# End of the kernel: the last block's staging split between two engines, and its reciprocal standard deviation from a ScalarE square root with one correction step

A Trainium2 kernel in raw Bass, reviewed for correctness before it was run.

## The reference

~~~python
import numpy as np
import jax
import jax.numpy as jnp
def _softmax(x, axis=-1):
    return jax.nn.softmax(x, axis=axis)
def _gelu(x):
    return jax.nn.gelu(x, approximate=True)
def _silu(x):
    return jax.nn.silu(x)
def _sigmoid(x):
    return jax.nn.sigmoid(x)
def _layernorm(x, axis=-1, eps=1e-05):
    m = jnp.mean(x, axis=axis, keepdims=True)
    v = jnp.var(x, axis=axis, keepdims=True)
    return (x - m) / jnp.sqrt(v + eps)
def _scatter_add(tgt, idx, src, axis=0):
    return tgt.at[idx].add(src)
def _segment_sum(src, seg, n):
    return jax.ops.segment_sum(src, seg, n)
kernel_name = 'mk_gnn_resnorm_d1_gnn_r8_602edb'
def setup_inputs(seed: int=0):
    np.random.seed(seed)
    _w = jnp.asarray
    def _rec_inputs():
        import jax
        import jax.numpy as jnp
        _gk = jax.random.key(seed)
        x = -0.0003713 + 1 * jax.random.normal(jax.random.fold_in(_gk, 1), (6250, 128), jnp.float32)
        _s = jax.random.randint(jax.random.fold_in(_gk, 2), (50000,), 0, 6250, jnp.int32)
        _d = jax.random.randint(jax.random.fold_in(_gk, 3), (50000,), 0, 6250, jnp.int32)
        _loop = jnp.arange(6250, dtype=jnp.int32)
        src = jnp.concatenate([_s, _d, _loop])
        dst = jnp.concatenate([_d, _s, _loop])
        _o = jnp.argsort(dst, stable=True)
        src = src[_o]
        dst = dst[_o]
        edge_attr_64 = 0.000102155 + 1.00015 * jax.random.normal(jax.random.fold_in(_gk, 11), (106250, 64), jnp.float32)
        edge_weight = jax.random.uniform(jax.random.fold_in(_gk, 13), (106250,), jnp.float32, 0.0, 0.999999)
        return (x, src, dst, edge_attr_64, edge_weight)
    x, src, dst, edge_attr_64, edge_weight = _rec_inputs()
    def _L0_gnn_setup():
        import jax, jax.numpy as jnp
        import numpy as np
        N_NODES = 12500
        N_EDGES = 62500
        IN_CH = 128
        EDGE_CH = 64
        def _glorot(key, shape):
            fan_in, fan_out = (shape[0], shape[1])
            lim = (6.0 / (fan_in + fan_out)) ** 0.5
            return jax.random.uniform(key, shape, jnp.float32, -lim, lim)
        key = jax.random.key(seed)
        ks = jax.random.split(key, 14)
        x = jax.random.normal(ks[0], (N_NODES, IN_CH), jnp.float32)
        edge_index = jax.random.randint(ks[1], (2, N_EDGES), 0, N_NODES, jnp.int64)
        edge_attr = jax.random.normal(ks[2], (N_EDGES, EDGE_CH), jnp.float32)
        timestamps = jax.random.uniform(ks[3], (N_EDGES,), jnp.float32)
        We1 = _glorot(ks[4], (EDGE_CH, 2 * EDGE_CH))
        be1 = jnp.zeros((2 * EDGE_CH,), jnp.float32)
        We2 = _glorot(ks[5], (2 * EDGE_CH, IN_CH))
        be2 = jnp.zeros((IN_CH,), jnp.float32)
        Wt = _glorot(ks[6], (1, IN_CH))
        bt = jnp.zeros((IN_CH,), jnp.float32)
        Wn1 = _glorot(ks[7], (2 * IN_CH, IN_CH))
        bn1 = jnp.zeros((IN_CH,), jnp.float32)
        Wn2 = _glorot(ks[8], (IN_CH, IN_CH))
        bn2 = jnp.zeros((IN_CH,), jnp.float32)
        return {'x': x, 'edge_index': edge_index, 'edge_attr': edge_attr, 'timestamps': timestamps, 'We1': We1, 'be1': be1, 'We2': We2, 'be2': be2, 'Wt': Wt, 'bt': bt, 'Wn1': Wn1, 'bn1': bn1, 'Wn2': Wn2, 'bn2': bn2}
    _L0_gnn_all = _L0_gnn_setup()
    _L0_gnn_in = {k: v for k, v in _L0_gnn_all.items() if k in ('We1', 'be1', 'We2', 'be2', 'Wt', 'bt', 'Wn1', 'bn1', 'Wn2', 'bn2')}
    del _L0_gnn_all
    return {'x': x, 'src': src, 'dst': dst, 'edge_attr_64': edge_attr_64, 'edge_weight': edge_weight, 'L0_gnn_We1': _L0_gnn_in['We1'], 'L0_gnn_be1': _L0_gnn_in['be1'], 'L0_gnn_We2': _L0_gnn_in['We2'], 'L0_gnn_be2': _L0_gnn_in['be2'], 'L0_gnn_Wt': _L0_gnn_in['Wt'], 'L0_gnn_bt': _L0_gnn_in['bt'], 'L0_gnn_Wn1': _L0_gnn_in['Wn1'], 'L0_gnn_bn1': _L0_gnn_in['bn1'], 'L0_gnn_Wn2': _L0_gnn_in['Wn2'], 'L0_gnn_bn2': _L0_gnn_in['bn2']}
def reference(x, src, dst, edge_attr_64, edge_weight, L0_gnn_We1, L0_gnn_be1, L0_gnn_We2, L0_gnn_be2, L0_gnn_Wt, L0_gnn_bt, L0_gnn_Wn1, L0_gnn_bn1, L0_gnn_Wn2, L0_gnn_bn2):
    import jax
    import jax.numpy as jnp
    def _L0_gnn_ref(x, edge_index, edge_attr, timestamps, We1, be1, We2, be2, Wt, bt, Wn1, bn1, Wn2, bn2):
        import jax, jax.numpy as jnp
        import numpy as np
        N_NODES = 12500
        N_EDGES = 62500
        IN_CH = 128
        EDGE_CH = 64
        def _glorot(key, shape):
            fan_in, fan_out = (shape[0], shape[1])
            lim = (6.0 / (fan_in + fan_out)) ** 0.5
            return jax.random.uniform(key, shape, jnp.float32, -lim, lim)
        ts = timestamps[:, None]
        ef = jax.nn.relu(edge_attr @ We1 + be1) @ We2 + be2
        tw = jax.nn.sigmoid(ts @ Wt + bt)
        ef = ef * tw
        row, col = (edge_index[0], edge_index[1])
        combined = jnp.concatenate([x[row], ef], axis=1)
        msg = jax.nn.relu(combined @ Wn1 + bn1) @ Wn2 + bn2
        out = jax.ops.segment_sum(msg, col, num_segments=x.shape[0])
        return out + x
    edge_index = jnp.stack([src, dst])
    x = _layernorm(x + _L0_gnn_ref(x, edge_index, edge_attr_64, edge_weight, L0_gnn_We1, L0_gnn_be1, L0_gnn_We2, L0_gnn_be2, L0_gnn_Wt, L0_gnn_bt, L0_gnn_Wn1, L0_gnn_bn1, L0_gnn_Wn2, L0_gnn_bn2), axis=-1)
    return x
_drawn_inputs = setup_inputs
def setup_inputs(seed=0):
    import zlib
    import numpy as np
    out = dict(_drawn_inputs(seed))
    spreads = {'L0_gnn_be1': (0.0, 0.1),
     'L0_gnn_be2': (0.0, 0.1),
     'L0_gnn_bt': (0.0, 0.678),
     'L0_gnn_bn1': (0.0, 0.1),
     'L0_gnn_bn2': (0.0, 0.1)}
    factors = {'edge_weight': 8.0, 'L0_gnn_Wt': 7.903}
    for name, (base, spread) in spreads.items():
        noise = np.random.default_rng([zlib.crc32(name.encode()), seed]).standard_normal(out[name].shape)
        drawn = base * np.exp(spread * noise) if base else spread * noise
        out[name] = jnp.asarray(drawn.astype(out[name].dtype))
    for name, factor in factors.items():
        out[name] = (out[name] * factor).astype(out[name].dtype)
    return out
~~~

## The kernel before

This version passed the check below.

Parts that the change does not touch are left out, as marked.

~~~python
from contextlib import ExitStack
import concourse.bass as bass
from concourse import mybir
ALU = mybir.AluOpType
ACT = mybir.ActivationFunctionType
AX_X = mybir.AxisListType.X
F32 = mybir.dt.float32
BF16 = mybir.dt.bfloat16
I32 = mybir.dt.int32
DVE_ENGINE = mybir.EngineType.DVE
PE_ENGINE = mybir.EngineType.PE
ACT_ENGINE = mybir.EngineType.Activation
SP_ENGINE = mybir.EngineType.SP
P = 128
TILES = 4
GE = TILES * P
SG = 4
SE = SG * GE
W = 64
EPS = 1e-5
NEWTON = 3
NEWTON_START = 0x5f375a86
RSTD_STEPS = 3 + 3 * NEWTON
BT = 4
XCH = 2
RING = 4
PAIR = 2
PE2 = PAIR * GE
EF_LAG, MSG_LAG, H_LAG, SUM_LAG, ADD_LAG, SUPER_LAG = 1, 2, 3, 3, 4, 6
RAW, RAW_BEFORE = 8, 4
ORDER = [0, 2, 1, 3]
SRC_AT = 7
W1, IDS = W + 1, 13
PART = (6, PAIR * TILES - 6)
CLOSE_FROM = 20
FETCH_ROWS, FETCH_STEPS = 13, 10
FETCHED = list(range(17, 98, FETCH_STEPS))
ACT_ROWS, ACT_STEPS, ACT_FROM = 6, 22, 10
ACT_FETCHED = list(range(ACT_FROM + ACT_STEPS, 100, ACT_STEPS))
def gnn_kernel(nc, x, src, dst, edge_attr, edge_weight, We1, be1, We2, be2, Wt, bt, Wn1, bn1, Wn2, bn2, out):
    N, C = x.shape
    E, F = edge_attr.shape
    SUPERS = 1 + E // SE
    G = SUPERS * SG
    SHARED = SUPERS * SE - E
    PAIRS = G // PAIR
    BODY = 4
    SLOTS = PAIR * BODY
    TURNS = SUPERS // 2
    SPAN_TABLES = 4
    SUFFIX_STEPS = next(n for n in range(16) if 1 << n >= SUPERS)
    STEPS = PAIRS + SUPER_LAG - 1
    ROWS = [P, G - P]
    BN = BT * P
    FULL = N // BN
    LAST = N - FULL * BN
    BLOCKS = [(P, BT)] * FULL + [(LAST, 1)]
    CHUNKS = FULL // XCH
    JOBS = BLOCKS + [(P, BT)] * RAW_BEFORE
    ZERO = -(-(N + W) // len(BLOCKS))
    assert C == P and F == 64 and E % SE and SUPERS % 2 == 0 and P < G <= 2 * P
    assert FULL % XCH == 0 and 0 < LAST <= P and 0 < SHARED <= GE
    assert TILES * C == BT * C and BT * C == BN and RAW == 2 * SG == SLOTS and RAW_BEFORE == SG
    table = nc.dram_tensor("node_table", (N, C), F32).ap()
    spans_dram = nc.dram_tensor("spans_dram", (G, 2), I32).ap()
    with ExitStack() as ctx:
        def sb(name, shape, dt=F32):
            return ctx.enter_context(nc.sbuf_tensor(name, shape, dt))
        def psum(name, shape):
            return ctx.enter_context(nc.psum_tensor(name, shape, F32))
        def sem(name):
            return ctx.enter_context(nc.semaphore(name))
        ident = sb("ident", [P, P])
        window_ids = sb("window_ids", [P, W])
        split_ids = sb("split_ids", [P, W1 // IDS, IDS + 1])
        we1 = sb("we1", [P, C])
        we2 = sb("we2", [P, C])
        wn1 = sb("wn1", [P, 2, C])
        wn2 = sb("wn2", [P, C])
        be1_c, be2_c, wt_c, bt_c = (sb(n, [P, 1]) for n in ("be1_c", "be2_c", "wt_c", "bt_c"))
        bn1_all = sb("bn1_all", [P, C])
        bn2_all = sb("bn2_all", [P, C])
        x_sb = sb("x_sb", [P, len(BLOCKS), BT * C])
        staged_own = sb("staged_own", [P, 3, BT * C])
        raw_own = sb("raw_own", [P, RAW - RAW_BEFORE, GE])
        acc = sb("acc", [P, 2, N + W])
        sums, counts = acc[:, 0, :], acc[:, 1, :]
        zero_c = sb("zero_c", [P, 1])
        src_rows = sb("src_rows", [P, 2, GE], I32)
        dst_rows = sb("dst_rows", [P, 2, GE], I32)
        span_f = sb("span_f", [P, 2, 2])
        span_i = sb("span_i", [P, 2, 2], I32)
        src_e = sb("src_e", [P, G, TILES], I32)
        raw_e = sb("raw_e", [P, RAW, TILES], I32)
        dst_e = sb("dst_e", [P, G, TILES])
        dst_more = sb("dst_more", [P, TILES])
        spans = sb("spans", [1, G, 2], I32)
        widths = sb("widths", [1, G])
        widest = sb("widest", [1, SUPERS], I32)
        widest_all = sb("widest_all", [1, 1], I32)
        least_from = sb("least_from", [1, 2, 2 * SUPERS])
        lowest = sb("lowest", [1, SUPERS], I32)
        ea = [sb(f"ea{i}", [P, SG, TILES * F]) for i in range(2)]
        ew = [sb(f"ew{i}", [P, SG, GE]) for i in range(2)]
# ... lines 105 to 122 left out
        xT = efw[:, :, :].rearrange("p a (b t n) -> p (a b) t n", b=2, t=BT)
        staged_sums, staged_counts = staged_own[:, 0, :], staged_own[:, 1, :]
        y_rows = staged_own[:, 2, :].rearrange("p (t c) -> p t c", c=C)
        psH = psum("psH", [P, 2, GE])
# ... lines 127 to 155 left out
        y_out = sem("y_out")
        ident_ready, zero_ready, window_ids_ready, tables_zero = (
            sem(n) for n in ("ident_ready", "zero_ready", "window_ids_ready", "tables_zero"))
        xT_ps, xT_ready, table_ps, table_ready = (sem(n) for n in ("xT_ps", "xT_ready", "table_ps", "table_ready"))
        raw_xT_ps, raw_xT_ready, raw_ps, raw_ready = (
# ... lines 161 to 164 left out
            sem(n) for n in ("src_ps", "dst_ps", "src_e_ready", "dst_e_ready"))
        span_found, span_ready, spans_ready = (sem(n) for n in ("span_found", "span_ready", "spans_ready"))
        eaT_ps, eaT_ready, h1_ps, h1_ready, tw_ready = (
            sem(n) for n in ("eaT_ps", "eaT_ready", "h1_ps", "h1_ready", "tw_ready"))
        ef_ps, efw_ready, msg_ps, pre_ready, h_ready = (
            sem(n) for n in ("ef_ps", "efw_ready", "msg_ps", "pre_ready", "h_ready"))
        onehot_ready, hits_ready, last_counted = (sem(n) for n in ("onehot_ready", "hits_ready", "last_counted"))
        sum_ps, sums_ready, acc_added, y_copied = (
            sem(n) for n in ("sum_ps", "sums_ready", "acc_added", "y_copied"))
        last_pre, last_h = sem("last_pre"), sem("last_h")
        more_first, more_onehot, more_moved, more_hits, more_counted, more_sum, more_added = (
            sem(n) for n in ("more_first", "more_onehot", "more_moved", "more_hits", "more_counted", "more_sum",
                             "more_added"))
        staged, lowest_step, mean_var_ready = sem("staged"), sem("lowest_step"), sem("mean_var_ready")
        end_ps, end_y = sem("end_ps"), sem("end_y")
        mean_var = sb("mean_var", [P, BT + 1, 2])
        var, half, rstd, shift = (sb(n, [P, BT + 1]) for n in ("var", "half", "rstd", "shift"))
        bits = sb("bits", [P, BT + 1], I32)
        class Room:
            def __init__(self, name, rows, n, at, free, bank, sums, counts, y, x_at):
                self.rows, self.bank, self.sums, self.counts, self.y, self.x_at = rows, bank, sums, counts, y, x_at
                self.at = at
                self.stats = sb(f"{name}_stats", [rows, n, 6])
                self.y_ps, self.y_ready, self.stats_ready, self.moments_ready = (
                    sem(f"{name}_{what}") for what in ("y_ps", "y_ready", "stats_ready", "moments_ready"))
                self.rstd_step, self.shift_ready, self.y_done = (
                    sem(f"{name}_{what}") for what in ("rstd_step", "shift_ready", "y_done"))
                self.free = free
        def tiled(a):
            return a.rearrange("p (t c) -> p t c", c=C)
        full = Room("full", P, BT, at=slice(0, BT), free=1, bank=psM[:, 0, :], sums=staged_sums, counts=staged_counts, y=y_rows,
                    x_at=lambda b, t, n: x_sb[:, bass.ds(b, 1), t * C:(t + n) * C]
                    .rearrange("p a (t c) -> p (a t) c", c=C))
        last = Room("last", LAST, 1, at=slice(BT, BT + 1), free=0, bank=psE[:, 0, :], sums=sums[:, FULL * BN:N], counts=counts[:, FULL * BN:N],
                    y=tiled(x_sb[0:LAST, FULL, 0:C]), x_at=lambda b, t, n: tiled(x_sb[0:LAST, FULL, t * C:(t + n) * C]))
        block = ctx.enter_context(nc.Block())
        def by_block(a):
            return a[0:FULL * BN].rearrange("(b p t) c -> p b (t c)", p=P, t=BT), a[FULL * BN:N]
        x_blocks, x_last = by_block(x)
        out_blocks, out_last = by_block(out)
# ... lines 205 to 261 left out
        STAGE, TILE, Y, SCALE, ROWS_AT = 0, 1, 3, 0, 1
# ... lines 263 to 301 left out
        N_WEIGHTS = len(loads_act) + len(loads_sp)
        @block.sync
        def _(sp):
# ... lines 305 to 357 left out
            def fetch_rows(n):
# ... lines 359 to 367 left out
                for part, row in zip(parts, rows):
                    sp.dma_start(fetched[part:part + 1, f % 2, :], table[bass.ds(row, 1), :])\
                        .then_inc(rows_in[f % 2], 16)
            for n in range(BODY, PAIRS):
# ... lines 372 to 375 left out
                fetch_rows(n)
                sp.wait_ge(tw_ready, n - BODY + 1)
                load_weights_of(n)
            sp.wait_ge(last.y_done, 1)
            sp.dma_start(out_last, x_sb[0:LAST, FULL, 0:C]).then_inc(y_out, 16)
        @block.gpsimd
        def _(pool):
            pool.memset(ident[:, :], 0.0).then_inc(ident_ready, 1)
            pool.wait_ge(ident_ready, 1)
            pool.affine_select(out=ident[:, :], in_=ident[:, :], compare_op=ALU.not_equal, fill=1.0,
                               base=0, pattern=[[-1, P]], channel_multiplier=1).then_inc(ident_ready, 1)
            pool.iota(window_ids[:, :], pattern=[[1, W]], base=0, channel_multiplier=0,
                      allow_small_or_imprecise_dtypes=True).then_inc(window_ids_ready, 1)
            pool.iota(split_ids[:, :, :], pattern=[[IDS, W1 // IDS], [1, IDS + 1]], base=0, channel_multiplier=0,
                      allow_small_or_imprecise_dtypes=True).then_inc(window_ids_ready, 1)
            pool.memset(zero_c[:, :], 0.0).then_inc(zero_ready, 1)
            def gather_rows(to, rows, index, landed, by=16):
                pool.indirect_dma_start(to, None, rows, bass.IndirectOffsetOnAxis(index, 0)).then_inc(landed, by)
            for g in range(RAW):
                if g % 2 == 0 and g <= SG:
                    pool.wait_ge(raw_e_in[g // 2], 16)
                for t in range(TILES):
                    gather_rows(raw_rows[g][:, t * C:(t + 1) * C], x, raw_e[:, g, ORDER[t]:ORDER[t] + 1], raw_in[g])
            pool.wait_ge(src_e_ready, 2)
            wait_table(pool)
            for p in range(RAW // PAIR, PAIRS):
                if p >= CLOSE_FROM:
                    pool.wait_ge(pre_ready, p - 1)
                    pool.nop(nofuse=True)
                elif p >= RAW // PAIR + BODY:
                    pool.wait_ge(pre_ready, p - (BODY - 1))
                    pool.nop(nofuse=True)
                for q in range(PAIR):
                    for t in range(TILES):
                        if p in FETCHED + ACT_FETCHED and q * TILES + t == PAIR * TILES - 1:
                            continue
                        if p < PAIRS - 1:
                            landed = gather_in[p % BODY][0 if q * TILES + t < PART[0] else 1]
                        else:
                            landed = last_gather_in[0 if q == 0 else 1 + t]
                        gather_rows(gathered[:, p % BODY * PAIR + q, t * C:(t + 1) * C], table,
                                    src_e[:, p * PAIR + q, t:t + 1], landed,
                                    32 if p in FETCHED + ACT_FETCHED and q * TILES + t == PAIR * TILES - 2 else 16)
        @block.scalar
        def _(act):
            for to, of in loads_first:
                act.dma_start(to, of).then_inc(wn1_in, 16)
            for to, of in loads_act:
                act.dma_start(to, of).then_inc(weights_in, 16)
            act.wait_ge(zero_ready, 1)
            nc.scalar.activation(shift[:, 0:1], zero_c[:, :], ACT.Sigmoid).then_inc(full.y_done, 1)
            def zero_counts(b):
                at = slice(b * ZERO, min(N + W, (b + 1) * ZERO))
                nc.scalar.activation(counts[:, at], zero_c[:, :].to_broadcast([P, at.stop - at.start]), ACT.Copy)\
                    .then_inc(tables_zero, 1)
            for b, (rows, n) in enumerate(JOBS):
                act.wait_ge(xT_ps, b + 1)
                wait(act, table_ps, b - (RING - 1))
                nc.scalar.activation(xT[:, b % RING, 0:n, 0:rows],
                                     xT_banks[b % 2].rearrange("p (t n) -> p t n", t=BT)[:, 0:n, 0:rows],
                                     ACT.Copy).then_inc(xT_ready, 1)
                if b < len(BLOCKS):
                    zero_counts(b)
            act.wait_ge(weights_in, 16 * N_WEIGHTS)
            blocks = count_blocks(act, "act_blocks")
            act_staged = count_blocks(act, "act_staged")
            def copy_sums(g, k):
                act.wait_ge(sum_ps, g + 1)
                nc.scalar.activation(found[:, k % BODY, :, 0, :], pair_sums, ACT.Copy).then_inc(sums_ready, 1)
            def place_rows(p):
                act.wait_ge(pre_ready, p - (BODY - 1))
                to = gathered[:, p % BODY * PAIR + PAIR - 1, (TILES - 1) * C:TILES * C]
                if p in FETCHED:
                    f = FETCHED.index(p)
                    act.wait_ge(rows_in[f % 2], (f // 2 + 1) * (16 * P))
                    nc.scalar.activation(to, fetched[:, f % 2, :], ACT.Copy).then_inc(placed, 1)
                else:
                    f = ACT_FETCHED.index(p)
                    act.wait_ge(act_rows_in[f % 2], (f // 2 + 1) * (16 * P))
                    nc.scalar.activation(to, act_fetched[:, f % 2, :], ACT.Copy).then_inc(act_placed, 1)
            def fetch_rows(s):
                f, at = divmod(s - ACT_FROM, ACT_STEPS)
# ... lines 458 to 478 left out
            def copy_raw(n):
                act.wait_ge(raw_xT_ps, n + 1)
                nc.scalar.activation(raw_xT, raw_bank, ACT.Copy).then_inc(raw_xT_ready, 1)
            def step(i, k):
                s = i * BODY + k
# ... lines 484 to 498 left out
                if live(i, k, 0):
                    act.wait_ge(eaT_ps, s + 1)
                    nc.scalar.activation(eaT[:, k % 2, :], psT[:, :], ACT.Copy).then_inc(eaT_ready, 1)
                if s < RAW - RAW_BEFORE - 1:
                    copy_raw(s)
# ... lines 504 to 519 left out
            def weigh(s):
                act.wait_ge(ew_in[s % BODY], s // BODY * 16 + 16)
                wait(act, efw_ready, s - 1)
                nc.scalar.activation(
                    tw[:, s % 2, :].rearrange("c (o i m) -> c o i m", o=2, i=2),
                    ew[s // 2 % 2][:, s % 2 * PAIR:(s % 2 + 1) * PAIR, :]
                    .rearrange("c q (p i o) -> c o i (q p)", i=2, o=2),
                    ACT.Sigmoid, bias=bt_c[:, :], scale=wt_c[:, :]).then_inc(tw_ready, 1)
            def relu_h1(s):
                act.wait_ge(h1_ps, s + 1)
                nc.scalar.activation(h1[:, s % 2, :], psH[:, :, :].rearrange("p r e -> p (r e)"), ACT.Relu,
                                     bias=be1_c[:, :]).then_inc(h1_ready, 1)
            def copy_tiles(t):
                nc.scalar.activation(y_rows[:, t:t + 2, :].rearrange("p t c -> p (t c)"), y_ps, ACT.Copy)\
                    .then_inc(y_copied, 1)
            def make_rows(room, b, tiles):
                act.wait_ge(room.shift_ready, b + 1)
                act.nop(nofuse=True)
                for t in tiles:
                    nc.scalar.activation(room.x_at(b, t, 1).rearrange("p a c -> p (a c)"), room.y[:, t, :],
                                         ACT.Identity, bias=shift[:, t:t + 1], scale=rstd[:, t:t + 1])\
                        .then_inc(room.y_done, 1)
            def make_block(b):
                make_rows(full, b, range(BT))
                store_block(b)
            def store_block(b):
                act.wait_ge(full.y_done, b * BT + (BT + full.free))
                act.dma_start(out_blocks[:, bass.ds(b, 1), :], x_sb[:, bass.ds(b, 1), :]).then_inc(y_out, 16)
            def stage(b):
                for to, of in ((staged_counts, counts), (staged_sums, sums)):
                    nc.scalar.activation(to.rearrange("c (t p) -> c t p", t=BT),
                                         of[:, bass.ds(b * BN, BN)].rearrange("c (p t) -> c t p", t=BT), ACT.Copy)\
                        .then_inc(staged, 1)
            def finish(i, k):
                if k == STAGE and 1 <= i <= TURNS:
                    low["before"] = low.get("now")
                if k == STAGE and 1 <= i < TURNS:
                    act.wait_ge(acc_added, (i * BODY - ADD_LAG + 1) * PAIR)
                    low["now"] = lowest_of(ACT_ENGINE, i)
                    finish_one(act, act_staged, low["now"], stage, True)
                if k == ROWS_AT and 2 <= i <= TURNS:
                    finish_one(act, blocks, low["before"], make_block, True)
            low = {}
            straight_line(act, step, finish)
            b = act.snap(blocks, min_val=0, max_val=FULL)
            with act.If(b < FULL):
                b = act.snap(blocks, min_val=0, max_val=FULL - 1)
                make_rows(full, b, range(BT // 2))
                store_block(b)
                with act.If(b < FULL - 1):
                    with act.Fori(b + 1, FULL) as b:
                        make_block(b)
            act.wait_ge(y_out, 16 * (FULL + 1))
        @block.tensor
        def _(pe):
            def transpose_ids(a, b):
                rows = ids_f[0:ROWS[b], a, b, :].rearrange("g (p j) -> g j p", j=TILES)
                for q, j in enumerate(ORDER):
                    mm = nc.tensor.transpose(ids_banks[a][b][:, q * P:q * P + ROWS[b]], rows[:, j, :],
                                             ident[0:ROWS[b], 0:ROWS[b]])
                mm.then_inc((src_ps, dst_ps)[a], 1)
            def transpose_x(b):
                rows, n = JOBS[b]
# ... lines 583 to 643 left out
            def node_tiles(b, t):
                if t == 0:
                    pe.wait_ge(staged, b * 2 + 2)
                    pe.nop(nofuse=True)
                for q in range(2):
                    mm = multiply_tile(P, full, slice((t + q) * P, (t + q + 1) * P), y_ps[:, q * C:(q + 1) * C])
                if t + 2 == BT:
                    mm.then_inc(full.y_ps, 1)
            def add_up_both(to, k, q, t):
                hot = onehot[:, (k - SUM_LAG) % 2, :, 0:W].rearrange("p (a t) w -> p t a w", a=PAIR)[:, t, :, :]
# ... lines 654 to 748 left out
            def multiply_counts():
# ... lines 750 to 752 left out
                with pe.If(b < FULL):
                    b = pe.snap(blocks, min_val=0, max_val=FULL - 1)
                    pe.wait_ge(staged, b * 2 + 1)
                    pe.nop(nofuse=True)
                    for t in range(BT):
# ... lines 758 to 778 left out
            def finish_all(b):
                pe.wait_ge(staged, b * 2 + 2)
                pe.nop(nofuse=True)
                for q in range(BT):
                    at = slice(q * P, (q + 1) * P)
                    mm = multiply_tile(P, full, at, full.bank[:, at])
                mm.then_inc(full.y_ps, 1)
            def end():
                if checked[PE_ENGINE]:
                    multiply_counts()
                pe.wait_ge(last_pre, 1 + TILES)
                pe.wait_ge(acc_added, G)
                nc.tensor.matmul(last.bank[0:LAST, 0:C], sums[:, FULL * BN:N], wn2[:, :], start=False, stop=True)\
                    .then_inc(last.y_ps, 1)
                b = pe.snap(blocks, min_val=0, max_val=FULL)
                with pe.If(b < FULL):
                    b = pe.snap(blocks, min_val=0, max_val=FULL - 1)
                    pe.wait_ge(staged, b * 2 + 2)
                    pe.nop(nofuse=True)
                    for t in range(BT):
                        nc.tensor.matmul(end_banks[t], staged_sums[:, t * P:(t + 1) * P], wn2[:, :],
                                         start=False, stop=True).then_inc(end_ps if t < BT - 1 else full.y_ps, 1)
                    with pe.If(b < FULL - 1):
                        with pe.Fori(b + 1, FULL) as b:
                            finish_all(b)
            low = {}
            main_loop(pe, PE_ENGINE, step, finish, end, {})
        @block.vector
        def _(dve):
            def cast(a, rows, b, done):
                nc.vector.tensor_copy(ids_f[0:ROWS[b], a, b, :], rows[0:ROWS[b], b, :]).then_inc(done, 1)
            def spread(ids, a, b, ready):
                nc.vector.tensor_copy(ids[:, b * P:b * P + ROWS[b], :].rearrange("p g q -> p q g"),
                                      ids_banks[a][b].rearrange("p (q g) -> p q g", q=TILES)[:, :, 0:ROWS[b]])\
                    .then_inc(ready, 1)
            def find_spans(b):
# ... lines 815 to 817 left out
            def move_ids(b):
                nc.vector.tensor_scalar(ids_f[0:ROWS[b], 1, b, :], ids_f[0:ROWS[b], 1, b, :],
                                        span_f[0:ROWS[b], b, 0:1], None, ALU.subtract).then_inc(dst_shifted, 1)
            def add_bias(to, bank):
                rows, n = to.shape[0], to.shape[1] // C
                return nc.vector.tensor_tensor(
                    tiled(to), tiled(bank[0:rows, 0:n * C]),
                    bn1_all[0:rows, :].rearrange("p (a c) -> p a c", a=1).to_broadcast([rows, n, C]), ALU.add)
            def add_bias_of(b):
                rows, n = JOBS[b]
# ... lines 828 to 850 left out
            def ids_part(b):
# ... lines 852 to 865 left out
                if b == 14:
# ... lines 867 to 871 left out
                    nc.vector.memset(ids_f[0:1, 1, 0, 0:SHARED], -1.0).then_inc(dst_moved, 2)
            nc.vector.memset(sums[:, :], 0.0).then_inc(tables_zero, 1)
            nc.vector.memset(mean_var[:, :, :], 1.0).then_inc(mean_var_ready, 1)
            dve.wait_ge(wn1_in, 32)
            for b in range(len(JOBS)):
# ... lines 877 to 900 left out
            def more_windows(m, s, wide):
                with dve.If(wide >= W):
                    dve.wait_ge(acc_added, upto(s - ADD_LAG) * PAIR)
                    if isinstance(s, int) and s > PAIRS + 1:
                        dve.wait_ge(last_counted, 2 * PAIR)
                    for q in range(SG):
                        lo, hi = span_of(DVE_ENGINE, m * SG + q)
                        with dve.If(hi - lo >= W):
# ... lines 909 to 913 left out
                            with dve.Fori(lo + W, hi + 1, W) as at:
# ... lines 915 to 923 left out
                                dve.wait_ge(more_sum, n)
                                add_at(sums, at, psE[:, 0, 0:W]).then_inc(more_added, 1)
                                dve.wait_ge(more_moved, n)
                                dve.wait_ge(more_counted, n)
# ... lines 928 to 965 left out
            def step(i, k):
# ... lines 967 to 976 left out
                if live(i, k, ADD_LAG):
                    g = s - ADD_LAG
                    lows = ahead.pop(k) if k in ahead else least_of(DVE_ENGINE, g * PAIR)
                    dve.wait_ge(sums_ready, g + 1)
                    wait(dve, acc_added, g * PAIR)
                    add_found(lows[0], (k - ADD_LAG) % BODY, 0).then_inc(acc_added, 1)
                if live(i, k, MSG_LAG):
                    g = s - MSG_LAG
# ... lines 985 to 987 left out
                if live(i, k, ADD_LAG):
                    g = s - ADD_LAG
                    dve.wait_ge(acc_added, g * PAIR + 1)
                    add_found(lows[1], (k - ADD_LAG) % BODY, 1).then_inc(acc_added, 1)
                if live(i, k, MSG_LAG):
                    hot(s - MSG_LAG, k, 1)
# ... lines 994 to 1023 left out
            def last_step(s):
                at = (PAIRS - 1) % BODY * PAIR
                if s == PAIRS + 1:
                    g = s - ADD_LAG
                    dve.wait_ge(sums_ready, g + 1)
                    for q in range(PAIR):
                        dve.wait_ge(acc_added, g * PAIR + q)
                        add_found(last_lows[g][q], g % BODY, q).then_inc(acc_added, 1)
                    dve.wait_ge(hits_ready, PAIRS)
                    for n in range(2 * PAIR):
                        if n == 0:
                            dve.wait_ge(acc_added, (g + 1) * PAIR)
                        else:
                            dve.wait_ge(last_counted, n)
# ... lines 1038 to 1056 left out
            def add_sums(g, q, of):
                dve.wait_ge(acc_added, g * PAIR + q)
                add_at(sums, last_lows[g][q], of).then_inc(acc_added, 1)
            def pre_tile(at, t):
                of = slice(t * C, (t + 1) * C)
# ... lines 1062 to 1066 left out
            blocks = count_blocks(dve, "dve_blocks")
            def stage_one(b, to, of):
                nc.vector.tensor_copy(to.rearrange("c (t p) -> c t p", t=BT),
                                      of[:, bass.ds(b * BN, BN)].rearrange("c (p t) -> c t p", t=BT))\
                    .then_inc(staged, 1)
            def stage(b):
                stage_one(b, staged_counts, counts)
                stage_one(b, staged_sums, sums)
            def stage_first_counts():
                b = dve.snap(blocks, min_val=0, max_val=FULL)
                with dve.If(b < FULL):
                    dve.wait_ge(last_counted, 2 * PAIR)
                    dve.nop(nofuse=True)
                    stage_one(dve.snap(blocks, min_val=0, max_val=FULL - 1), staged_counts, counts)
            def make_y(room, b, n, product):
                nc.vector.scalar_tensor_tensor(room.y, room.x_at(b, 0, n), 2.0, product,
                                               ALU.mult, ALU.add).then_inc(room.y_ready, 1)
                dve.wait_ge(room.y_ready, b + 1)
                dve.nop(nofuse=True)
                for t in range(n):
                    nc.vector.bn_stats(room.stats[:, t, :], room.y[:, t, :]).then_inc(room.stats_ready, 1)
            def moments(room, b, n):
                dve.wait_ge(room.stats_ready, b * n + n)
                dve.nop(nofuse=True)
                for t in range(n):
                    nc.vector.bn_aggr(mean_var[0:room.rows, room.at, :][:, t, :], room.stats[:, t, :])\
                        .then_inc(room.moments_ready, 1)
                dve.wait_ge(room.moments_ready, b * n + n)
            def start_scale(room, b, at):
                nc.vector.tensor_scalar(var[0:room.rows, at], mean_var[0:room.rows, at, 1], EPS, None, ALU.add)\
                    .then_inc(room.rstd_step, 1)
                dve.wait_ge(room.rstd_step, b * RSTD_STEPS + 1)
                nc.vector.tensor_scalar(bits[0:room.rows, at], var[0:room.rows, at].bitcast(I32), 1, None,
                                        ALU.logical_shift_right).then_inc(room.rstd_step, 1)
                dve.wait_ge(room.rstd_step, b * RSTD_STEPS + 2)
                nc.vector.tensor_scalar(rstd[0:room.rows, at].bitcast(I32), bits[0:room.rows, at], -1.0,
                                        float(NEWTON_START), ALU.mult, ALU.add).then_inc(room.rstd_step, 1)
            def newton(room, b, at, n):
                before = b * RSTD_STEPS + (3 + 3 * n)
                to, own, x = half[0:room.rows, at], rstd[0:room.rows, at], var[0:room.rows, at]
                dve.wait_ge(room.rstd_step, before)
                nc.vector.tensor_tensor(to, own, x, ALU.mult).then_inc(room.rstd_step, 1)
                dve.wait_ge(room.rstd_step, before + 1)
                nc.vector.scalar_tensor_tensor(to, to, -0.5, own, ALU.mult, ALU.mult).then_inc(room.rstd_step, 1)
                dve.wait_ge(room.rstd_step, before + 2)
                nc.vector.scalar_tensor_tensor(own, to, 1.5, own, ALU.add, ALU.mult).then_inc(room.rstd_step, 1)
            def find_shift(room, b, at):
                dve.wait_ge(room.rstd_step, b * RSTD_STEPS + RSTD_STEPS)
                nc.vector.scalar_tensor_tensor(shift[0:room.rows, at], mean_var[0:room.rows, at, 0], -1.0,
                                               rstd[0:room.rows, at], ALU.mult, ALU.mult).then_inc(room.shift_ready, 1)
            def scale(room, b, at):
                start_scale(room, b, at)
                for m in range(NEWTON):
                    newton(room, b, at, m)
                find_shift(room, b, at)
            def make_row(room, b, t):
                nc.vector.tensor_scalar(room.x_at(b, t, 1), room.y[:, t:t + 1, :],
                                        rstd[0:room.rows, room.at][:, t:t + 1], shift[0:room.rows, room.at][:, t:t + 1],
                                        ALU.mult, ALU.add).then_inc(room.y_done, 1)
            def block_y(b):
                dve.wait_ge(y_copied, b * 2 + 2)
                dve.nop(nofuse=True)
                make_y(full, b, BT, y_rows)
            def block_scale(b):
                moments(full, b, BT)
                scale(full, b, full.at)
            low = {}
            def finish(i, k):
                if k == SCALE and not (isinstance(i, int) and not 2 <= i <= TURNS):
                    finish_one(dve, blocks, lowest_of(DVE_ENGINE, i - 1), block_scale, True)
                if k == STAGE and not (isinstance(i, int) and not 1 <= i < TURNS):
# ... lines 1138 to 1140 left out
            def y_of(b):
                dve.wait_ge(full.y_ps, b + 1)
                dve.nop(nofuse=True)
                make_y(full, b, BT, tiled(full.bank[:, :]))
            def end_tile(b, t):
                return nc.vector.scalar_tensor_tensor(full.y[:, t:t + 1, :], full.x_at(b, t, 1), 2.0,
                                                      tiled(end_banks[t]), ALU.mult, ALU.add)
            def last_y():
                dve.wait_ge(last.y_ps, 1)
                make_y(last, 0, 1, tiled(last.bank[0:LAST, 0:C]))
                moments(last, 0, 1)
            def finish_all(b):
                stage(b)
                y_of(b)
                moments(full, b, BT)
                scale(full, b, full.at)
            def end():
                dve.wait_ge(acc_added, G)
                b = dve.snap(blocks, min_val=0, max_val=FULL)
                with dve.If(b < FULL):
                    b = dve.snap(blocks, min_val=0, max_val=FULL - 1)
                    stage_one(b, staged_sums, sums)
                    last_y()
                    for t in range(BT + 1):
                        if t < BT - 1:
                            dve.wait_ge(end_ps, t + 1)
                            end_tile(b, t).then_inc(end_y, 1)
                        elif t == BT - 1:
                            dve.wait_ge(full.y_ps, b + 1)
                            dve.nop(nofuse=True)
                            end_tile(b, t).then_inc(full.y_ready, 1)
                        if t == BT:
                            dve.wait_ge(full.y_ready, b + 1)
                            dve.nop(nofuse=True)
                        elif t:
                            dve.wait_ge(end_y, t)
                        if t:
                            nc.vector.bn_stats(full.stats[:, t - 1, :], full.y[:, t - 1, :]).then_inc(full.stats_ready, 1)
                    moments(full, b, BT)
                    scale(full, b, slice(0, BT + 1))
                    dve.wait_ge(full.shift_ready, b + 1)
                    dve.nop(nofuse=True)
                    make_row(last, 0, 0)
                    for t in range(BT // 2, BT):
                        make_row(full, b, t)
                    with dve.If(b < FULL - 1):
                        with dve.Fori(b + 1, FULL) as b:
                            dve.wait_ge(full.y_done, b * BT + full.free)
                            dve.nop(nofuse=True)
                            finish_all(b)
                with dve.Else():
                    last_y()
                    scale(last, 0, last.at)
                    dve.wait_ge(last.shift_ready, 1)
                    make_row(last, 0, 0)
            main_loop(dve, DVE_ENGINE, step, finish, end, ahead)
_INS = ['x', 'src', 'dst', 'edge_attr_64', 'edge_weight', 'L0_gnn_We1', 'L0_gnn_be1', 'L0_gnn_We2', 'L0_gnn_be2',
        'L0_gnn_Wt', 'L0_gnn_bt', 'L0_gnn_Wn1', 'L0_gnn_bn1', 'L0_gnn_Wn2', 'L0_gnn_bn2']
_OUT = ((6250, 128), 'float32')
def kernel(**inputs):
# ... lines 1201 to 1206 left out
    for name in _INS:
        a = _np.ascontiguousarray(inputs[name])
        arrays[f"in_{name}"] = a
        args.append(nc.dram_tensor(f"in_{name}", a.shape, _mybir.dt.from_np(a.dtype), kind="ExternalInput").ap())
    shape, dtype = _OUT
    args.append(nc.dram_tensor("out_y", shape, _mybir.dt.from_np(_np.dtype(dtype)), kind="ExternalOutput").ap())
# ... lines 1213 to 1216 left out
~~~

## The change

The tail after the last edge group is serial, so the change shortens it. ScalarE stages the upper two tiles of the block's sums while VectorE stages the lower two. ScalarE then computes `ROOT_BY * sqrt(var + EPS)` straight from the moments, with the Sqrt table loaded early by a small dummy activation. VectorE replaces the shift seed and three Newton rounds by a reciprocal and one third-order correction, with its constants folded into `ROOT_BY = 8/3`.

~~~diff
--- before.py
+++ after.py
@@ -20,8 +20,9 @@
 EPS = 1e-5
 NEWTON = 3
 NEWTON_START = 0x5f375a86
 RSTD_STEPS = 3 + 3 * NEWTON
+ROOT_BY = 8.0 / 3.0
 BT = 4
 XCH = 2
 RING = 4
 PAIR = 2
@@ -85,8 +86,9 @@
         raw_own = sb("raw_own", [P, RAW - RAW_BEFORE, GE])
         acc = sb("acc", [P, 2, N + W])
         sums, counts = acc[:, 0, :], acc[:, 1, :]
         zero_c = sb("zero_c", [P, 1])
+        eps_c, eps_root = sb("eps_c", [P, 1]), sb("eps_root", [P, 1])
         src_rows = sb("src_rows", [P, 2, GE], I32)
         dst_rows = sb("dst_rows", [P, 2, GE], I32)
         span_f = sb("span_f", [P, 2, 2])
         span_i = sb("span_i", [P, 2, 2], I32)
@@ -176,8 +178,9 @@
             sem(n) for n in ("more_first", "more_onehot", "more_moved", "more_hits", "more_counted", "more_sum",
                              "more_added"))
         staged, lowest_step, mean_var_ready = sem("staged"), sem("lowest_step"), sem("mean_var_ready")
         end_ps, end_y = sem("end_ps"), sem("end_y")
+        end_staged, end_root, end_step = sem("end_staged"), sem("end_root"), sem("end_step")
         mean_var = sb("mean_var", [P, BT + 1, 2])
         var, half, rstd, shift = (sb(n, [P, BT + 1]) for n in ("var", "half", "rstd", "shift"))
         bits = sb("bits", [P, BT + 1], I32)
         class Room:
@@ -387,8 +390,9 @@
             pool.iota(window_ids[:, :], pattern=[[1, W]], base=0, channel_multiplier=0,
                       allow_small_or_imprecise_dtypes=True).then_inc(window_ids_ready, 1)
             pool.iota(split_ids[:, :, :], pattern=[[IDS, W1 // IDS], [1, IDS + 1]], base=0, channel_multiplier=0,
                       allow_small_or_imprecise_dtypes=True).then_inc(window_ids_ready, 1)
+            pool.memset(eps_c[:, :], ROOT_BY * ROOT_BY * EPS).then_inc(zero_ready, 1)
             pool.memset(zero_c[:, :], 0.0).then_inc(zero_ready, 1)
             def gather_rows(to, rows, index, landed, by=16):
                 pool.indirect_dma_start(to, None, rows, bass.IndirectOffsetOnAxis(index, 0)).then_inc(landed, by)
             for g in range(RAW):
@@ -421,9 +425,9 @@
             for to, of in loads_first:
                 act.dma_start(to, of).then_inc(wn1_in, 16)
             for to, of in loads_act:
                 act.dma_start(to, of).then_inc(weights_in, 16)
-            act.wait_ge(zero_ready, 1)
+            act.wait_ge(zero_ready, 2)
             nc.scalar.activation(shift[:, 0:1], zero_c[:, :], ACT.Sigmoid).then_inc(full.y_done, 1)
             def zero_counts(b):
                 at = slice(b * ZERO, min(N + W, (b + 1) * ZERO))
                 nc.scalar.activation(counts[:, at], zero_c[:, :].to_broadcast([P, at.stop - at.start]), ACT.Copy)\
@@ -549,8 +553,12 @@
                 for to, of in ((staged_counts, counts), (staged_sums, sums)):
                     nc.scalar.activation(to.rearrange("c (t p) -> c t p", t=BT),
                                          of[:, bass.ds(b * BN, BN)].rearrange("c (p t) -> c t p", t=BT), ACT.Copy)\
                         .then_inc(staged, 1)
+            def stage_half(b):
+                nc.scalar.activation(staged_sums.rearrange("c (t p) -> c t p", t=BT)[:, BT // 2:BT, :],
+                                     sums[:, bass.ds(b * BN, BN)].rearrange("c (p t) -> c t p", t=BT)[:, BT // 2:BT, :],
+                                     ACT.Copy).then_inc(end_staged, 1)
             def finish(i, k):
                 if k == STAGE and 1 <= i <= TURNS:
                     low["before"] = low.get("now")
                 if k == STAGE and 1 <= i < TURNS:
@@ -563,8 +571,15 @@
             straight_line(act, step, finish)
             b = act.snap(blocks, min_val=0, max_val=FULL)
             with act.If(b < FULL):
                 b = act.snap(blocks, min_val=0, max_val=FULL - 1)
+                nc.scalar.activation(eps_root[:, :], eps_c[:, :], ACT.Sqrt)
+                act.wait_ge(acc_added, G)
+                stage_half(b)
+                act.wait_ge(full.moments_ready, b * BT + BT)
+                act.nop(nofuse=True)
+                nc.scalar.activation(half[:, :], mean_var[:, :, 1], ACT.Sqrt, bias=eps_c[:, :],
+                                     scale=ROOT_BY * ROOT_BY).then_inc(end_root, 1)
                 make_rows(full, b, range(BT // 2))
                 store_block(b)
                 with act.If(b < FULL - 1):
                     with act.Fori(b + 1, FULL) as b:
@@ -795,8 +810,10 @@
                     b = pe.snap(blocks, min_val=0, max_val=FULL - 1)
                     pe.wait_ge(staged, b * 2 + 2)
                     pe.nop(nofuse=True)
                     for t in range(BT):
+                        if t == BT // 2:
+                            pe.wait_ge(end_staged, 1)
                         nc.tensor.matmul(end_banks[t], staged_sums[:, t * P:(t + 1) * P], wn2[:, :],
                                          start=False, stop=True).then_inc(end_ps if t < BT - 1 else full.y_ps, 1)
                     with pe.If(b < FULL - 1):
                         with pe.Fori(b + 1, FULL) as b:
@@ -1118,8 +1135,24 @@
                 start_scale(room, b, at)
                 for m in range(NEWTON):
                     newton(room, b, at, m)
                 find_shift(room, b, at)
+            def end_scale(b):
+                nc.vector.tensor_scalar(var[:, :], mean_var[:, :, 1], EPS, None, ALU.add).then_inc(end_step, 1)
+                dve.wait_ge(end_root, 1)
+                nc.vector.reciprocal(rstd[:, :], half[:, :]).then_inc(end_step, 1)
+                dve.wait_ge(end_step, 2)
+                nc.vector.scalar_tensor_tensor(half[:, :], rstd[:, :], ROOT_BY * ROOT_BY, var[:, :], ALU.mult, ALU.mult)\
+                    .then_inc(end_step, 1)
+                dve.wait_ge(end_step, 3)
+                nc.vector.tensor_tensor(half[:, :], half[:, :], rstd[:, :], ALU.mult).then_inc(end_step, 1)
+                dve.wait_ge(end_step, 4)
+                nc.vector.scalar_tensor_tensor(half[:, :], half[:, :], -10.0 / 3.0, half[:, :], ALU.add, ALU.mult)\
+                    .then_inc(end_step, 1)
+                dve.wait_ge(end_step, 5)
+                nc.vector.scalar_tensor_tensor(rstd[:, :], half[:, :], 5.0, rstd[:, :], ALU.add, ALU.mult)\
+                    .then_inc(full.rstd_step, RSTD_STEPS)
+                find_shift(full, b, slice(0, BT + 1))
             def make_row(room, b, t):
                 nc.vector.tensor_scalar(room.x_at(b, t, 1), room.y[:, t:t + 1, :],
                                         rstd[0:room.rows, room.at][:, t:t + 1], shift[0:room.rows, room.at][:, t:t + 1],
                                         ALU.mult, ALU.add).then_inc(room.y_done, 1)
@@ -1158,9 +1191,12 @@
                 dve.wait_ge(acc_added, G)
                 b = dve.snap(blocks, min_val=0, max_val=FULL)
                 with dve.If(b < FULL):
                     b = dve.snap(blocks, min_val=0, max_val=FULL - 1)
-                    stage_one(b, staged_sums, sums)
+                    nc.vector.tensor_copy(
+                        staged_sums.rearrange("c (t p) -> c t p", t=BT)[:, 0:BT // 2, :],
+                        sums[:, bass.ds(b * BN, BN)].rearrange("c (p t) -> c t p", t=BT)[:, 0:BT // 2, :])\
+                        .then_inc(staged, 1)
                     last_y()
                     for t in range(BT + 1):
                         if t < BT - 1:
                             dve.wait_ge(end_ps, t + 1)
@@ -1176,9 +1212,9 @@
                             dve.wait_ge(end_y, t)
                         if t:
                             nc.vector.bn_stats(full.stats[:, t - 1, :], full.y[:, t - 1, :]).then_inc(full.stats_ready, 1)
                     moments(full, b, BT)
-                    scale(full, b, slice(0, BT + 1))
+                    end_scale(b)
                     dve.wait_ge(full.shift_ready, b + 1)
                     dve.nop(nofuse=True)
                     make_row(last, 0, 0)
                     for t in range(BT // 2, BT):
~~~

## The check

The check is the build for the chip, then a run in the instruction-level simulator with its race detector on. The run must end, and the outputs must be finite and agree with the reference within bounds. The ways it can end:

A. it passes
B. a data race: two accesses to the same memory (SBUF, PSUM or DRAM) that nothing orders, a PSUM bank conflict among them
C. a semaphore race: a wait that different increments can meet, or an increment or clear that is not ordered with a wait and can change what the wait sees
D. deadlock or hang: instructions wait on each other for ever, whether the build finds the cycle, the simulator stops, or the run times out
E. NaN or inf turns up in an output or on the way
F. wrong values: finite, but they differ from the reference by more than the check allows
G. a read of memory that was never written or still holds another tile's data, or an access out of bounds
H. the build refuses the kernel: no space, an operand or instruction that the hardware rules do not allow, or a check of the builder such as low-precision accumulation
I. the chip stops the program with an error

## The review, before the run

**Staged sums.** VectorE writes tiles 0 and 1 and raises `staged`. ScalarE writes tiles 2 and 3 and raises `end_staged`. The column ranges 0–255 and 256–511 do not overlap.
- TensorE waits `staged, b * 2 + 2`, and at `t == BT // 2` waits `end_staged, 1`, so each tile is read after its own writer. Per block `staged` still rises by two, counts then sums.
- ScalarE reads `sums` behind `act.wait_ge(acc_added, G)`. That is the total count, and TensorE and VectorE wait for the same value.
- The earlier TensorE reads of `staged_sums`, for block b-1, are behind ScalarE. In its last turn it waited `shift_ready` for that block, which follows `y_copied` and so the matmuls.
- Later blocks in `finish_all` rewrite `staged_sums` only after `full.y_done`, which ScalarE raises after `stage_half`.

**Moments.** ScalarE reads all of `mean_var[:, :, 1]` behind `full.moments_ready >= b*BT+BT`.
- Column BT comes from the `last` room. `last_y()` runs `moments(last, 0, 1)`, which waits `last.moments_ready` before VectorE issues the full block's `bn_aggr`. The one wait therefore covers both rooms.
- N = 6250 gives FULL = 12 and LAST = 106. Rows 106–127 of column BT hold the 1.0 from the `mean_var` memset, so nothing unwritten is read.
- The next block's `bn_aggr` cannot satisfy the wait early, since it needs `y_done` from rows made after the square root.

**`half`, `rstd`, `var`.** The earlier Newton uses of `half` finished before block b-1's `find_shift`, which VectorE passed before raising these moments.
- `end_root` orders ScalarE's write before the reciprocal reads it. The reciprocal overwrites `rstd` only after ScalarE has passed its earlier row work.
- `end_step` is 1 after `var` and 2 after the reciprocal, and the wait for 2 needs both. Steps 3, 4 and 5 are each waited for in turn.
- The last operation adds `RSTD_STEPS` = 12 to `full.rstd_step`, the value `find_shift` waits for and later blocks count from. A compute increment above 1 is already used in `then_inc(dst_moved, 2)`.

**Deadlock.** ScalarE has finished `straight_line` before it waits `acc_added, G`, so VectorE can reach that count. The chain is `end_staged` → TensorE tiles → VectorE moments → ScalarE root → `end_root` → VectorE shift → ScalarE rows, with no cycle. Near 194 of 208 groups b should be 11 and the If branch runs. If b = FULL, neither engine enters the new code, and the Else branch keeps the old `scale`.

**Constants.** `eps_c` and `zero_c` each raise `zero_ready`, and ScalarE waits for 2. No other wait on `zero_ready` is visible. `eps_root` is written once and never read.

**Numerics.** With k = 8/3 and r = 1/(k·s·(1+d)), u = k²·r²·v is near 1. The code forms `(u - 10/3)*u`, adds 5 and multiplies by r. At u = 1 this is 8/3 · 3/(8s) = 1/s. It is the third-order form (15 − 10u + 3u²)/8. The Trainium skill's ScalarE activation page measures Sqrt at up to 58 ULP over [1,2), and the correction removes an error of that size. EPS is scaled by k² inside the root and added unscaled to `var`, which is consistent.

**Build.** The bias is a `[P, 1]` tile and the scale an immediate. The dummy Sqrt leaves out the bias as the existing Sigmoid does. Slicing an access pattern after `bass.ds` and `rearrange` is the one less familiar form. Two tiny tiles and three semaphores are added.

**Least trusted:** the one ScalarE read of `mean_var` across both rooms, which rests on order carried through VectorE's waits, including a wait on `mean_var_ready` in the lines left out.

A 89%, B 3%, C 2%, D 1%, E 0.5%, F 1.5%, G 0.5%, H 2%, I 0.5%

Forecast: A.

## The result

The version passed the check. It also gave the right result on a Trainium2 chip.

## Which parts matter

Each of these was run through the same check:

- the change without its part at lines 391 to 425 (from `pool.memset(zero_c[:, :], 0.0).then_inc(zero_ready, 1)`) of the kernel before: read memory that it had not written, or went out of bounds ("RuntimeError: Attempt to read data for sbuf tensor eps_c (id: 24) accessed memory that's uninitialized")
- the change without its part at lines 553 to 567 (from `def finish(i, k):`) of the kernel before: deadlocked ("DeadlockException: Deadlock detected! / simulate(): machine quiescent with 13 timeline(s) still parked — deadlock: /   core 0 I-19280: parked on SemWait { wait: SyncWait { sync_type: semaphore, id: 218, ant_name: Some("full_shift_ready"), wait_mode: sem_ge_reg, wait_value: None, wait_reg: Some("Activation_tmp_19277") }, receive_overhead_ns: 4 }")

## Why

**The branch ran.** Both runs with a part left out failed for want of something used only inside the `If(b < FULL)` branches: `eps_c` in one, ScalarE's half of the staging and its root in the other. The new code was therefore executed, and the pass does not come from the untouched Else path.

**`eps_c`.** Pool writes it and then `zero_c`, each raising `zero_ready`. ScalarE waits `act.wait_ge(zero_ready, 2)` before any activation. Without the memset and that wait, the run stopped with "Attempt to read data for sbuf tensor eps_c". The first reader in ScalarE's code order is the dummy `nc.scalar.activation(eps_root[:, :], eps_c[:, :], ACT.Sqrt)`; the message names no instruction. A wait left at 1 could be met by the `eps_c` memset alone, leaving `zero_c` unguarded (not run).

**The handshake.** In the `If`, the three engines stand in this order:
- TensorE waits `staged`, multiplies tiles 0 and 1, waits `pe.wait_ge(end_staged, 1)`, then multiplies tiles 2 and 3.
- VectorE waits `end_ps` for 1, 2 and 3 in turn, then `full.y_ps`. It forms the moments, waits `end_root`, and raises `shift_ready`.
- ScalarE runs `stage_half` and the root, and only then waits `shift_ready` in `make_rows`.

With ScalarE's lines removed, ScalarE parked on "full_shift_ready", as the tool shows. By the code, TensorE then waits for an `end_staged` that nobody raises. VectorE waits for `end_ps` 3 at t = 2, ahead of its `end_root` wait. The other 12 parked timelines are not printed. Moving `make_rows` between `stage_half` and the root should deadlock too: ScalarE would wait `shift_ready` while VectorE waits `end_root` (not run).

**Separate counter for the second half.** `staged` still rises by two per block, as `pe.wait_ge(staged, b * 2 + 2)` needs. Had `stage_half` raised `staged` as well, TensorE's wait could be met by either engine's half, and later blocks would count one too many (not run).

**One read over two rooms.** `mean_var[:, :, 1]` has column BT from the `last` room, but ScalarE waits only `full.moments_ready`. `moments(last, 0, 1)` ends with a wait on `last.moments_ready` before VectorE issues the full block's `bn_aggr`, so that wait covers both. The memset to 1.0 fills rows 106 to 127 of column BT.

**`half` and `rstd`.** `end_root` stands before the reciprocal, and `end_step` 2 to 5 separate the dependent steps. ScalarE's last reads of `rstd` for the block before are closed by its own `full.y_done` wait in `store_block`. The final step adds `RSTD_STEPS`, the 12 that `find_shift` expects. An increment of 1 would leave VectorE waiting on itself (not run).

**Numbers.** The root is k·s(1+d) with k = 8/3, so u = k²r²v = 1/(1+d)². Then (u² − 10u/3 + 5)·r is (15 − 10u + 3u²)/8 · 1/(s(1+d)), with a remaining relative error near 5/16·(u−1)³.
- At the 58 ULP that the Trainium skill's "ScalarE: Activation LUTs" measures over [1,2), u − 1 is about 1.4e-5, and the rest is far below fp32.
- At the generator's budget of 65536 ULP, u − 1 is about 1.6e-2 and the rest about 1.2e-6.
- `scale=ROOT_BY` without the square would make u about 8/3 and the result about 1.97/s (not run).

**Not settled.** No run prints b, so whether the later `Fori` ran is unknown. `b = FULL` was not exercised in the runs shown. No time is given, so nothing here shows that the change is faster.

## On a chip

This version also gave the right result on a Trainium2 chip; that is one run, under one timing. The Trainium skill's "ScalarE: Activation LUTs" calls the budget of the Sqrt table loose; the code leans on that table only as a starting value. One chip run says nothing of other inputs, where b may differ.

## The review in hindsight

The forecast was right. The step that the runs bear on most was writing the chain `end_staged` → tiles → moments → root → `end_root` → shift → rows and finding no cycle in it. The run without ScalarE's lines broke exactly that chain and deadlocked. The place named as least trusted, one wait on `full.moments_ready` for both rooms, raised no race in the passing run.

Two weak spots are real. The review speaks of "a wait on `mean_var_ready` in the lines left out" as if it were known, though nothing printed shows it. It also says the correction "removes an error of that size" without putting the error through the formula. The cubic remainder would have shown a relative error near 1.2e-6 even at the 65536 ULP budget. "b should be 11" was an estimate, and the runs confirm only that the `b < FULL` branch was taken.

## What to carry to other kernels

When work of one engine is split with another, write down each engine's waits and raises in code order and check that each raise stands before any wait of the same engine that cannot be met without that raise. Leaving out one engine's part here deadlocked the kernel. When a new constant tile joins an existing ready semaphore with a raise ahead of those already counted, raise the waited count at every wait on that semaphore and check that such a wait orders its writer before its first reader, a dummy table-loading read included. When a table value replaces a computed seed, put the table's error through the correction's remainder.
